# A change to a kernel

A Trainium2 kernel in Tile for eight cores. Each change is traced through the code before it is run; then its result is given, and at the end why.

## The inputs

From the reference program:

~~~python
kernel_name = 'mk_recurrent_d1_jaxref_r4_32292f'
~~~

The reference program's inputs, by name, type and shape, before any split over the cores:

~~~text
L0_attn_x: bfloat16 [1, 4096, 256]
L0_attn_ln_gamma: bfloat16 [256]
L0_attn_ln_beta: bfloat16 [256]
L0_attn_W_up: bfloat16 [256, 256]
L0_attn_b_up: bfloat16 [256]
L0_attn_conv_w: bfloat16 [128, 1, 3]
L0_attn_conv_b: bfloat16 [128]
L0_attn_W_delta: bfloat16 [128, 128]
L0_attn_b_delta: bfloat16 [128]
L0_attn_W_B: bfloat16 [128, 64]
L0_attn_W_C: bfloat16 [128, 64]
L0_attn_A_log: bfloat16 [128, 64]
L0_attn_D: bfloat16 [128]
L0_attn_W_down: bfloat16 [128, 256]
L0_attn_b_down: bfloat16 [256]
L0_ffn_gate: bfloat16 [256, 8]
L0_ffn_experts_w1: bfloat16 [8, 256, 1024]
L0_ffn_experts_w2: bfloat16 [8, 1024, 256]
L0_ffn_experts_w3: bfloat16 [8, 256, 1024]
~~~

## The kernel

This version passes the check below.

~~~python
import numpy as np
import ml_dtypes
from contextlib import ExitStack
from concourse import mybir, bass
F = mybir.dt.float32
B = mybir.dt.bfloat16
U32 = mybir.dt.uint32
A = mybir.ActivationFunctionType
O = mybir.AluOpType
ET = mybir.EngineType
G = [list(range(8))]
CAP = 160
NE = 8
BF = ml_dtypes.bfloat16
EPS = 1e-5
def input_shard_spec():
    return {"L0_attn_A_log": (("core_a", "core_b", "hbm"), None)}
def _consts():
    ident = np.eye(128)
    tri = (np.arange(128)[:, None] < np.arange(128)[None, :]).astype(np.float64)
    ones = np.ones((128, 128))
    sely = np.zeros((128, 8, 16))
    selb = np.zeros((64, 8, 128))
    for j in range(8):
        for dd in range(2):
            sely[dd * 64:(dd + 1) * 64, j, 2 * j + dd] = 1
            for q in range(4):
                selb[q * 16 + 2 * j + dd, j, dd * 64:(dd + 1) * 64] = 1
    iota = np.broadcast_to(np.arange(CAP), (128, CAP))
    c = np.concatenate([ident, tri, ones, sely.reshape(128, -1), iota], axis=1)
    return c.astype(BF), selb.reshape(64, -1).astype(BF)
def kernel(tc, ins, outs):
    nc = tc.nc
    x = ins["L0_attn_x"]
    cb_np, selb_np = _consts()
    cb_d = nc.inline_tensor(cb_np, name="cbf")
    selb_d = nc.inline_tensor(selb_np, name="selbd")
    slot = np.stack([np.arange(128), 128 + np.arange(128) % 32], axis=1)
    fconst = np.concatenate(
        [np.eye(128), np.broadcast_to(np.arange(8), (128, 8)), slot], axis=1
    ).astype(np.float32)
    cf_d = nc.inline_tensor(fconst, name="cf32")
    mask_np = np.ones((8, 128), np.float32)
    mask_np[0] = 0
    mask_d = nc.inline_tensor(mask_np, name="hmask")
    with ExitStack() as st:
        cp = st.enter_context(tc.sbuf_pool(name="cp", bufs=1))
        wp = st.enter_context(tc.sbuf_pool(name="wp", bufs=3))
        xp = st.enter_context(tc.sbuf_pool(name="xp", bufs=1))
        fst = ExitStack()
        st1 = ExitStack()
        tp = fst.enter_context(tc.sbuf_pool(name="tp", bufs=1))
        ps = st.enter_context(tc.psum_pool(name="ps", bufs=1))
        dp = st.enter_context(tc.tile_pool(name="dr", bufs=1, space=bass.MemoryType.DRAM))
        st.enter_context(tc.manual_schedule(engines={ET.Activation, ET.SP, ET.Pool, ET.DVE, ET.PE}))
        nc.scalar.preload_act_table_set("natural_log_exp_and_others")
        def bank2(name):
            return ps.tile([128, 2, 512], F, name=name, tag="Gp", bufs=3)
        pid = nc.sync.partition_id()
        xt = cp.tile([128, 6, 256], B, name="xt")
        nc.vector.memset(xt[:, 1, :], 0.0)
        nc.vector.memset(xt[:, 5, :], 0.0)
        xr = x[0].rearrange("(p r q) h -> r q p h", p=4, r=8, q=128)
        xq = x[0].rearrange("(t q) h -> t q h", q=128)
        xh = x[0, 7 * 128:31 * 128].rearrange("(p r q) h -> r p q h", p=3, r=8, q=128)
        nc.sync.dma_start(out=xt[:, 0, :], in_=xr[bass.ds(pid, 1), :, 0, :].rearrange("o q h -> (o q) h"))
        nc.sync.dma_start(out=xt[0:2, 1, :], in_=xq[bass.ds((pid + 31) % 32, 1), 126:128, :].rearrange("o q h -> (o q) h"))
        nc.sync.dma_start(out=xt[:, 2:5, :], in_=xr[bass.ds(pid, 1), :, 1:4, :].rearrange("o q p h -> (o q) p h"))
        for p in range(3):
            nc.sync.dma_start(out=xt[2 * p:2 * p + 2, 5, :], in_=xh[bass.ds(pid, 1), p, 126:128, :].rearrange("o q h -> (o q) h"))
        hm = cp.tile([128, 1], F, name="hm")
        nc.sync.dma_start(out=hm[:], in_=mask_d[bass.ds(pid, 1), :].rearrange("o q -> q o"))
        wup = tp.tile([128, 2, 256], B, name="wup")
        nc.scalar.dma_start(out=wup[:], in_=ins["L0_attn_W_up"].rearrange("(k p) d -> p k d", p=128))
        gam = cp.tile([128, 2], B, name="gam")
        bet = cp.tile([128, 2], B, name="bet")
        bup = cp.tile([128, 2], B, name="bup")
        nc.scalar.dma_start(out=gam[:], in_=ins["L0_attn_ln_gamma"].rearrange("(k p) -> p k", p=128))
        nc.scalar.dma_start(out=bet[:], in_=ins["L0_attn_ln_beta"].rearrange("(k p) -> p k", p=128))
        nc.scalar.dma_start(out=bup[:], in_=ins["L0_attn_b_up"].rearrange("(k p) -> p k", p=128))
        cf = cp.tile([128, 138], F, name="cf")
        nc.gpsimd.dma_start(out=cf[:], in_=cf_d[:, :])
        identf = cf[:, 0:128]
        iota8 = cf[:, 128:136]
        slotid = cf[:, 136:138]
        vec = cp.tile([128, 6], B, name="vec")
        nc.scalar.dma_start(out=vec[:, 0:3], in_=ins["L0_attn_conv_w"].rearrange("d o k -> d (o k)"))
        for i, nm in enumerate(("L0_attn_conv_b", "L0_attn_b_delta", "L0_attn_D")):
            (nc.gpsimd if i else nc.scalar).dma_start(out=vec[:, 3 + i:4 + i], in_=ins[nm].rearrange("(p o) -> p o", o=1))
        wdl = cp.tile([128, 128], B, name="wdl")
        nc.gpsimd.dma_start(out=wdl[:], in_=ins["L0_attn_W_delta"][:, :])
        wb2 = cp.tile([128, 2, 64], B, name="wb2")
        wc2 = cp.tile([128, 2, 64], B, name="wc2")
        nc.gpsimd.dma_start(out=wb2[:, 0, :], in_=ins["L0_attn_W_B"][:, :])
        nc.gpsimd.dma_start(out=wc2[:, 0, :], in_=ins["L0_attn_W_C"][:, :])
        selbt = cp.tile([64, 8, 128], B, name="selbt")
        nc.sync.dma_start(out=selbt[:], in_=selb_d[:, :].rearrange("p (j c) -> p j c", j=8))
        cb = cp.tile([128, 3 * 128 + 128 + CAP], B, name="cb")
        nc.sync.dma_start(out=cb[:], in_=cb_d[:, :])
        ident = cb[:, 0:128]
        tri = cb[:, 128:256]
        ones = cb[:, 256:384]
        sely = cb[:, 384:512].rearrange("p (j c) -> p j c", j=8)
        iota = cb[:, 512:512 + CAP]
        gtb = cp.tile([128, 2, 8], B, name="gtb")
        nc.sync.dma_start(out=gtb[:], in_=ins["L0_ffn_gate"].rearrange("(k p) e -> p k e", p=128))
        alog = tp.tile([8, 128], B, name="alog")
        nc.sync.dma_start(out=alog[:], in_=ins["L0_attn_A_log"].rearrange("(j dd) n -> j (dd n)", dd=2))
        w1t, w3t, w2t = {}, {}, {}
        def load_13(e):
            w1t[e] = wp.tile([128, 2, 1024], B, name="w1", tag="w1")
            w3t[e] = wp.tile([128, 2, 1024], B, name="w3", tag="w3")
            nc.sync.dma_start(out=w1t[e][:], in_=ins["L0_ffn_experts_w1"][e].rearrange("(k p) i -> p k i", p=128))
            nc.sync.dma_start(out=w3t[e][:], in_=ins["L0_ffn_experts_w3"][e].rearrange("(k p) i -> p k i", p=128))
        def load_2(e):
            w2t[e] = wp.tile([128, 8, 256], B, name="w2", tag="w2")
            nc.sync.dma_start(out=w2t[e][:], in_=ins["L0_ffn_experts_w2"][e].rearrange("(c p) h -> p c h", p=128))
        def load_w(e):
            if e < NE:
                load_13(e)
                load_2(e)
        eps = cp.tile([128, 2], F, name="eps")
        nc.vector.memset(eps[:, 0:1], EPS)
        nc.vector.memset(eps[:, 1:2], EPS * EPS)
        for h in (wb2, wc2):
            nc.gpsimd.tensor_copy(out=h[:, 1, :], in_=h[:, 0, :])
        st6 = cp.tile([128, 6, 6], F, name="st6")
        mv = cp.tile([128, 6, 2], F, name="mv")
        lnw = cp.tile([128, 6], F, name="lnw")
        rs12 = cp.tile([128, 6], F, name="rs12")
        nb12 = cp.tile([128, 6], F, name="nb12")
        yn = tp.tile([128, 6, 256], F, name="yn")
        def ln(s0, s1):
            for t in range(s0, s1):
                nc.vector.bn_stats(out=st6[:, t, :], in_=xt[:, t, :])
            for t in range(s0, s1):
                nc.vector.bn_aggr(out=mv[:, t, :], in_=st6[:, t, :])
        def ln_act(s0, s1):
            sl = slice(s0, s1)
            nc.scalar.activation(out=lnw[:, sl], in_=mv[:, sl, 1], func=A.Ln, bias=eps[:, 1:2], scale=1.0 + EPS)
            nc.scalar.activation(out=rs12[:, sl], in_=lnw[:, sl], func=A.Exp, scale=-0.5)
        def ln_norm(s0, s1, eng):
            sl = slice(s0, s1)
            nc.vector.scalar_tensor_tensor(out=nb12[:, sl], in0=mv[:, sl, 0], scalar=-1.0, in1=rs12[:, sl], op0=O.mult, op1=O.mult)
            for t in range(s0, s1):
                eng.tensor_scalar(out=yn[:, t, :], in0=xt[:, t, :], scalar1=rs12[:, t:t + 1], scalar2=nb12[:, t:t + 1], op0=O.mult, op1=O.add)
        ln(0, 2)
        ln_act(0, 2)
        gamf = cp.tile([128, 2], F, name="gamf")
        nc.vector.tensor_copy(out=gamf[:], in_=gam[:])
        wupg = cp.tile([128, 2, 256], B, name="wupg")
        for k in range(2):
            nc.vector.tensor_scalar(out=wupg[:, k, :], in0=wup[:, k, :], scalar1=gamf[:, k:k + 1], scalar2=None, op0=O.mult)
        ln_norm(0, 2, nc.vector)
        pm = ps.tile([128, 2], F, name="pm", tag="M")
        for c in range(2):
            for k in range(2):
                nc.tensor.matmul(pm[:, c:c + 1], lhsT=wup[:, k, c * 128:(c + 1) * 128], rhs=bet[:, k:k + 1], start=k == 0, stop=k == 1)
        bias_up = cp.tile([128, 2], F, name="bias_up")
        nc.vector.tensor_tensor(out=bias_up[:], in0=pm[:], in1=bup[:], op=O.add)
        vf = cp.tile([128, 6], F, name="vf")
        nc.vector.tensor_copy(out=vf[:], in_=vec[:])
        yn32 = tp.tile([128, 2, 4, 128], F, name="yn32")
        ub = cp.tile([128, 4, 128], B, name="ub")
        yb, dlt, dud, dlt_c, dud_c = {}, [], [], {}, {}
        B2 = [cp.tile([128, 8, 128], B, name=f"B2_{p}") for p in range(4)]
        C2 = [cp.tile([128, 8, 128], B, name=f"C2_{p}") for p in range(4)]
        fr = {}
        ylo = tp.tile([128, 2, 4, 128], B, name="ylo")
        def front_up(g, p0, n, slots, hs):
            y2 = bank2("yT")
            yT = [y2[:, k, 0:130 * n].rearrange("p (a b) -> p a b", a=n) for k in range(2)]
            for k in range(2):
                nc.tensor.transpose(yT[k][:, :, 0:2], yn[0:2 * n, hs, k * 128:(k + 1) * 128], identf[0:2 * n, 0:2 * n])
                for i, s in enumerate(slots):
                    nc.tensor.transpose(yT[k][:, i, 2:130], yn[:, s, k * 128:(k + 1) * 128], identf)
            ynb = cp.tile([128, 2, n, 130], B, name=f"ynb{g}")
            yb[g] = ynb
            nc.vector.tensor_copy(out=ynb[:, 0], in_=yT[0])
            nc.scalar.activation(out=ynb[:, 1], in_=yT[1], func=A.Copy)
            for k in range(2):
                nc.scalar.activation(out=yn32[:, k, p0:p0 + n], in_=yT[k][:, :, 2:130], func=A.Copy)
        def front_lo(g, p0, n):
            nc.gpsimd.tensor_tensor(out=ylo[:, :, p0:p0 + n], in0=yn32[:, :, p0:p0 + n], in1=yb[g][:, :, :, 2:130], op=O.subtract)
        def front_conv(g, p0, n):
            ynb = yb[g]
            lp = bank2("lp")[:, 0, 0:130 * n].rearrange("p (a b) -> p a b", a=n)
            for k in range(2):
                nc.tensor.matmul(lp, lhsT=wupg[:, k, 0:128], rhs=ynb[:, k], start=k == 0, stop=k == 1)
            fr[g, 3] = lp
        def front_conv2(g, p0, n):
            lp = fr[g, 3]
            lf = tp.tile([128, n, 130], F, name=f"lf{g}")
            c1 = tp.tile([128, n, 128], F, name=f"c1{g}")
            fr[g, 4] = (lf, c1)
            if g == 1:
                nc.scalar.activation(out=lf[:], in_=lp, func=A.Identity, bias=bias_up[:, 0:1])
                nc.scalar.activation(out=c1[:], in_=lf[:, :, 2:130], func=A.Identity, scale=vf[:, 2:3], bias=vf[:, 3:4])
        def front_conv3(g, p0, n):
            lp = fr[g, 3]
            lf, c1 = fr[g, 4]
            if g == 0:
                nc.vector.tensor_scalar(out=lf[:], in0=lp, scalar1=bias_up[:, 0:1], scalar2=None, op0=O.add)
                nc.vector.tensor_scalar(out=lf[:, 0, 0:2], in0=lf[:, 0, 0:2], scalar1=hm[:], scalar2=None, op0=O.mult)
                nc.vector.tensor_scalar(out=c1[:], in0=lf[:, :, 2:130], scalar1=vf[:, 2:3], scalar2=vf[:, 3:4], op0=O.mult, op1=O.add)
            nc.vector.scalar_tensor_tensor(out=c1[:], in0=lf[:, :, 1:129], scalar=vf[:, 1:2], in1=c1[:], op0=O.mult, op1=O.add)
            nc.vector.scalar_tensor_tensor(out=c1[:], in0=lf[:, :, 0:128], scalar=vf[:, 0:1], in1=c1[:], op0=O.mult, op1=O.add)
            eu = tp.tile([128, n, 128], F, name=f"eu{g}")
            nc.vector.tensor_scalar(out=eu[:], in0=c1[:], scalar1=-80.0, scalar2=None, op0=O.max)
            nc.scalar.activation(out=eu[:], in_=eu[:], func=A.Exp, scale=-1.0)
            nc.scalar.activation(out=eu[:], in_=eu[:], func=A.Ln, bias=1.0)
            nc.scalar.activation(out=eu[:], in_=eu[:], func=A.Exp, scale=-1.0)
            fr[g, 0] = (c1, eu)
        def front_u(g, p0, n):
            c1, eu = fr[g, 0]
            u = ub[:, p0:p0 + n, :]
            nc.vector.tensor_tensor(out=u, in0=c1[:], in1=eu[:], op=O.mult)
        def front_delta(g, p0, n):
            u = ub[:, p0:p0 + n, :]
            z2 = bank2("zb")
            z3 = bank2("zc")
            zd, bps = (z2[:, k, 0:128 * n].rearrange("p (a b) -> p a b", a=n) for k in range(2))
            cps = z3[:, 0, 0:128 * n].rearrange("p (a b) -> p a b", a=n)
            nc.tensor.matmul(zd, lhsT=wdl[:], rhs=u, start=True, stop=True)
            nc.tensor.matmul(bps, lhsT=wb2[:].rearrange("p a b -> p (a b)"), rhs=u, start=True, stop=True)
            nc.tensor.matmul(cps, lhsT=wc2[:].rearrange("p a b -> p (a b)"), rhs=u, start=True, stop=True)
            fr[g, 2] = (zd, bps, cps)
        def front_delta2(g, p0, n):
            u = ub[:, p0:p0 + n, :]
            zd, bps, cps = fr[g, 2]
            az = tp.tile([128, n, 128], F, name=f"az{g}")
            nc.scalar.activation(out=az[:], in_=zd, func=A.Abs, bias=vf[:, 4:5])
            nc.scalar.activation(out=az[:], in_=az[:], func=A.Exp, scale=-1.0)
            nc.scalar.activation(out=az[:], in_=az[:], func=A.Ln, bias=1.0)
            dlf = tp.tile([128, n, 128], F, name=f"dlf{g}")
            b2l = tp.tile([128, n, 128], B, name=f"b2l{g}")
            if g == 1:
                nc.scalar.activation(out=dlf[:], in_=zd, func=A.Relu, bias=vf[:, 4:5])
                nc.scalar.activation(out=b2l[:], in_=bps, func=A.Copy)
            else:
                nc.vector.tensor_scalar(out=dlf[:], in0=zd, scalar1=vf[:, 4:5], scalar2=0.0, op0=O.add, op1=O.max)
                nc.vector.tensor_copy(out=b2l[:], in_=bps)
            c2l = tp.tile([128, n, 128], B, name=f"c2l{g}")
            nc.scalar.activation(out=c2l[:], in_=cps, func=A.Copy)
            nc.vector.tensor_tensor(out=dlf[:], in0=dlf[:], in1=az[:], op=O.add)
            dul = tp.tile([128, n, 128], B, name=f"dul{g}")
            nc.vector.tensor_tensor(out=dul[:], in0=dlf[:], in1=u, op=O.mult)
            hl = tp.tile([128, 2, n, 128], B, name=f"hl{g}")
            nc.vector.tensor_copy(out=hl[:, 0], in_=dlf[:])
            nc.vector.tensor_tensor(out=hl[:, 1], in0=dlf[:], in1=hl[:, 0], op=O.subtract)
            fr[g, 1] = (b2l, c2l, dul, hl)
        exd = {}
        dus = tp.tile([16, 1, 8, 128], B, name="dus")
        for g, (p0, n) in enumerate(((0, 1), (1, 3))):
            exd[g] = (cp.tile([64, n, 8, 128], B, name=f"dlt{g}"), dp.tile([16, n, 8, 128], B, name=f"dud{g}"))
            for i in range(n):
                dlt_c[p0 + i] = (exd[g][0], i)
                dud_c[p0 + i] = (exd[g][1], i)
        def ex_outs(g, p0, n):
            return ([dus[:]] if g == 0 else []) + [exd[g][0][:], exd[g][1][:]] + [B2[p][:] for p in range(p0, p0 + n)] + [C2[p][:] for p in range(p0, p0 + n)]
        def ex_send(cc, g, p0, n):
            dl_t, du_t = exd[g]
            b2l, c2l, dul, hl = fr[g, 1]
            pat = "R (S a) q c -> S a q R c"
            S = cc.sems
            i1 = 0
            ib, ic = [], []
            def bc(i):
                ib.append(cc.remote_dma_broadcast_einops(B2[p0 + i][:], b2l[:, i], remote_sem=S[2 + 2 * i], repeat="R p c -> S p R c"))
                ic.append(cc.remote_dma_broadcast_einops(C2[p0 + i][:], c2l[:, i], remote_sem=S[3 + 2 * i], repeat="R p c -> S p R c"))
            if g == 0:
                bc(0)
            for q in range(4):
                i1 += cc.remote_dma_broadcast_einops(dl_t[16 * q:16 * q + 16], hl[:, q % 2], remote_sem=S[1], rearrange=pat)
            if g == 0:
                i2 = cc.remote_dma_broadcast_einops(dus[:], dul[:], remote_sem=S[4], rearrange=pat)
            i0 = cc.remote_dma_broadcast_einops(du_t[:], dul[:], remote_sem=S[0], rearrange=pat)
            if g == 1:
                for i in range(n):
                    bc(i)
            cc.wait_inc(S[0], i0, acquire=[du_t[:]])
            cc.wait_inc(S[1], i1, acquire=[dl_t[:]])
            if g == 0:
                cc.wait_inc(S[4], i2, acquire=[dus[:]])
            for i in range(n):
                cc.wait_inc(S[2 + 2 * i], ib[i], acquire=[B2[p0 + i][:]])
                cc.wait_inc(S[3 + 2 * i], ic[i], acquire=[C2[p0 + i][:]])
        with tc.collective(replica_groups=G, shared_outs=ex_outs(0, 0, 1), sems=5) as cc:
            front_up(0, 0, 1, [0], 1)
            ln(2, 4)
            front_conv(0, 0, 1)
            front_conv2(0, 0, 1)
            front_conv3(0, 0, 1)
            ln(4, 6)
            ln_act(2, 6)
            front_u(0, 0, 1)
            ln_norm(2, 6, nc.gpsimd)
            front_delta(0, 0, 1)
            front_delta2(0, 0, 1)
            ex_send(cc, 0, 0, 1)
        pa = ps.tile([128, 8], B, name="pa", tag="M")
        nc.tensor.transpose(pa[:, 0:8], alog[:], ident[0:8, 0:8])
        aneg = cp.tile([128, 8], F, name="aneg")
        nc.scalar.activation(out=aneg[:], in_=pa[:], func=A.Exp)
        nc.vector.tensor_scalar(out=aneg[:], in0=aneg[:], scalar1=-1.0, scalar2=None, op0=O.mult)
        last = cp.tile([128, 8], F, name="last")
        dub, dAs, ypsd, bs = {}, {}, {}, {}
        def load_du(p, q):
            du_t, i = dud_c[p]
            t = xp.tile([128, 2, 1024], B, name="dub", tag="dub", bufs=4)
            dub[p, q] = t
            for dd in range(2):
                src = du_t[:].rearrange("(j dd) q r c -> dd q j (r c)", dd=2)[dd:dd + 1, i, 2 * q:2 * q + 2, :]
                nc.sync.dma_start(out=t[64 * dd:64 * dd + 64], in_=src.broadcast_to((64, 2, 1024)))
        def ex(s):
            p, j = divmod(s, 8)
            dl_t, i = dlt_c[p]
            dA = xp.tile([128, 1024], F, name="dA", tag="dA", bufs=7)
            dAs[s] = dA
            dl = bank2("dl")
            for hh in range(2):
                nc.tensor.matmul(dl[:, hh, :], lhsT=selbt[32 * hh:32 * hh + 32, j, :], rhs=dl_t[32 * hh:32 * hh + 32, i, 4 * hh:4 * hh + 4, :],
                                 start=True, stop=True, tile_position=(32 * hh, 0))
            nc.scalar.activation(out=dA[:], in_=dl[:].rearrange("p a b -> p (a b)"), func=A.Exp, scale=aneg[:, j:j + 1])
        def bstep(s):
            p, j = divmod(s, 8)
            b = xp.tile([128, 1024], B, name="b", tag="b", bufs=4)
            bs[s] = b
            if s < 1:
                t = bank2("dup")
                for hh in range(2):
                    nc.tensor.matmul(t[:, hh, :], lhsT=selbt[0:16, j, :], rhs=dus[:, 0, 4 * hh:4 * hh + 4, :], start=True, stop=True)
                nc.vector.tensor_tensor(out=b[:], in0=B2[p][:].rearrange("p a b -> p (a b)"), in1=t[:].rearrange("p a b -> p (a b)"), op=O.mult)
                return
            nc.gpsimd.tensor_tensor(out=b[:], in0=B2[p][:].rearrange("p a b -> p (a b)"), in1=dub[p, j // 2][:, j % 2, :], op=O.mult)
        hs, chs = {}, {}
        PCH = (4, 5, 6, 8, 10, 11, 12, 14, 16, 17, 18, 20, 22, 23, 25, 27)
        def hstep(s):
            p, j = divmod(s, 8)
            h = xp.tile([128, 1024], B, name="h", tag="h", bufs=3)
            hs[s] = h
            nc.vector.tensor_tensor_scan(out=h[:], data0=dAs[s][:], data1=bs[s][:], initial=0.0 if p == 0 else last[:, j:j + 1], op0=O.mult, op1=O.add)
        def chstep(s):
            p, j = divmod(s, 8)
            h = hs[s]
            if p < 3:
                nc.vector.tensor_copy(out=last[:, j:j + 1], in_=h[:, 1023:1024])
            ch = xp.tile([128, 1024], B, name="ch", tag="ch", bufs=3)
            chs[s] = ch
            eng = nc.gpsimd if s in PCH else nc.vector
            eng.tensor_tensor(out=ch[:], in0=C2[p][:].rearrange("p a b -> p (a b)"), in1=h[:], op=O.mult)
        def ystep(s):
            p, j = divmod(s, 8)
            if j == 0:
                ypsd[p] = ps.tile([128, 512], F, name="yps", tag="M" if p % 2 else "Y", bufs=1)
            for hh in range(2):
                nc.tensor.matmul(ypsd[p][32 * hh:32 * hh + 16, :], lhsT=sely[:, j, :], rhs=chs[s][:, hh * 512:(hh + 1) * 512],
                                 start=j == 0, stop=j == 7, tile_position=(0, 32 * hh))
        nex, nb, nl = [0], [0], [0]
        ysb, yT_in = {}, {}
        def yevac(p):
            y = xp.tile([16, 8, 128], B, name="ysb", tag="ysb", bufs=1)
            for hh in range(2):
                if p == 3 and hh == 1:
                    nc.vector.tensor_copy(out=y[:, 4:8, :], in_=ypsd[p][32:48, :].rearrange("p (a b) -> p a b", a=4))
                    continue
                nc.scalar.activation(out=y[:, 4 * hh:4 * hh + 4, :], in_=ypsd[p][32 * hh:32 * hh + 16, :].rearrange("p (a b) -> p a b", a=4), func=A.Copy)
            ysb[p] = y
        def LD(k=1):
            for _ in range(k):
                if nl[0] < 16:
                    load_du(nl[0] // 4, nl[0] % 4)
                    nl[0] += 1
        def E(k=1):
            for _ in range(k):
                if nex[0] < 32:
                    ex(nex[0])
                    nex[0] += 1
        def bpre(k):
            while nb[0] < min(32, k):
                bstep(nb[0])
                nb[0] += 1
        def slot(s, nE=0, units=(), pe=(), mid=(), b=3):
            if s % 2 == 1 and s > 2:
                LD()
            bpre(s + b)
            if s < 32:
                hstep(s)
            for u in units:
                unit_mm(*u)
            E(nE)
            if 11 <= s < 28 and s % 8 == 3:
                yevac(s // 8 - 1)
            if 0 <= s - 3 < 32:
                ystep(s - 3)
            for f in pe:
                f()
            if 0 <= s - 1 < 32:
                chstep(s - 1)
            if 11 <= s < 28 and s % 8 == 3:
                send_y(s // 8 - 1)
            for u in units:
                unit_hid(*u)
            for f in mid:
                f()
        def send_y(p):
            yr = cp.tile([128, 128], B, name=f"yr{p}")
            with tc.collective(replica_groups=G, shared_outs=[yr[:]], sems=1) as cc:
                i = cc.remote_dma_broadcast_einops(yr[:], ysb[p][:], remote_sem=cc.sems[0], rearrange="R a S c -> S (R a) c")
                cc.wait_inc(cc.sems[0], i, acquire=[yr[:]])
            yT_in[p] = yr
        load_w(0)
        LD(4)
        load_w(1)
        load_w(2)
        TS = [0, 2, 3, 4]
        cc1 = st1.enter_context(tc.collective(replica_groups=G, shared_outs=ex_outs(1, 1, 3), sems=8))
        front_up(1, 1, 3, [2, 3, 4], 5)
        front_lo(0, 0, 1)
        front_lo(1, 1, 3)
        E(1)
        bpre(1)
        front_conv(1, 1, 3)
        front_conv2(1, 1, 3)
        E(1)
        slot(0, 0, mid=(lambda: front_conv3(1, 1, 3), lambda: bpre(2)), b=1)
        lg = ps.tile([128, 4, 8], F, name="lg", tag="M")
        for p in range(4):
            for k in range(2):
                hi = yb[0][:, k, 0, 2:130] if p == 0 else yb[1][:, k, p - 1, 2:130]
                nc.tensor.matmul(lg[:, p, :], lhsT=hi, rhs=gtb[:, k, :], start=k == 0, stop=False)
                nc.tensor.matmul(lg[:, p, :], lhsT=ylo[:, k, p, :], rhs=gtb[:, k, :], start=False, stop=k == 1)
        lnv = cp.tile([128, 6], F, name="lnv")
        rstd1 = cp.tile([128, 6], F, name="rstd1")
        std2 = cp.tile([128, 6], F, name="std2")
        nc.scalar.activation(out=lnv[:], in_=mv[:, :, 1], func=A.Ln, bias=eps[:, 0:1])
        nc.scalar.activation(out=rstd1[:], in_=lnv[:], func=A.Exp, scale=-0.5)
        nc.scalar.activation(out=std2[:], in_=lnw[:], func=A.Exp, scale=0.5)
        nb1 = cp.tile([128, 6], F, name="nb1")
        nc.vector.scalar_tensor_tensor(out=nb1[:], in0=mv[:, :, 0], scalar=-1.0, in1=rstd1[:], op0=O.mult, op1=O.mult)
        xnb = cp.tile([128, 4, 256], B, name="xnb")
        for p in range(4):
            s = TS[p]
            nc.gpsimd.tensor_scalar(out=xnb[:, p, :], in0=xt[:, s, :], scalar1=rstd1[:, s:s + 1], scalar2=nb1[:, s:s + 1], op0=O.mult, op1=O.add)
        E(1)
        slot(1, 0, b=2)
        front_u(1, 1, 3)
        front_delta(1, 1, 3)
        nc.vector.tensor_tensor(out=std2[:], in0=std2[:], in1=rstd1[:], op=O.mult)
        L = lg
        m8 = cp.tile([128, 4, 8], F, name="m8")
        ix = cp.tile([128, 4, 8], U32, name="ix")
        for p in range(4):
            nc.vector.max(out=m8[:, p, :], in_=L[:, p, :])
            nc.vector.max_index(out=ix[:, p, :], in_max=m8[:, p, :], in_values=L[:, p, :])
        ixf = cp.tile([128, 4, 2], F, name="ixf")
        nc.vector.tensor_copy(out=ixf[:], in_=ix[:, :, 0:2])
        oh = [cp.tile([128, 4, 8], F, name=f"oh{i}") for i in range(2)]
        i8b = iota8.unsqueeze(1).broadcast_to((128, 4, 8))
        for i in range(2):
            nc.vector.tensor_tensor(out=oh[i][:], in0=i8b, in1=ixf[:, :, i:i + 1].broadcast_to((128, 4, 8)), op=O.is_equal)
        sel = cp.tile([128, 4, 8], B, name="sel")
        nc.vector.tensor_tensor(out=sel[:], in0=oh[0][:], in1=oh[1][:], op=O.add)
        dm = cp.tile([128, 4], F, name="dm")
        nc.vector.tensor_tensor(out=dm[:], in0=m8[:, :, 1], in1=m8[:, :, 0], op=O.subtract)
        nc.vector.tensor_tensor(out=dm[:, 0:1], in0=dm[:, 0:1], in1=std2[:, 0:1], op=O.mult)
        nc.vector.tensor_tensor(out=dm[:, 1:4], in0=dm[:, 1:4], in1=std2[:, 2:5], op=O.mult)
        w12 = cp.tile([128, 2, 4], F, name="w12")
        e2 = cp.tile([128, 4], F, name="e2")
        nc.scalar.activation(out=e2[:], in_=dm[:], func=A.Exp)
        pp = ps.tile([128, 4, 8], F, name="pp", tag="M")
        for p in range(4):
            for p2 in range(p + 1):
                nc.tensor.matmul(pp[:, p, :], lhsT=tri if p2 == p else ones, rhs=sel[:, p2, :], start=p2 == 0, stop=p2 == p)
        slot(2, 0, b=3)
        front_delta2(1, 1, 3)
        E(1)
        bpre(7)
        ex_send(cc1, 1, 1, 3)
        st1.close()
        nc.vector.tensor_scalar(out=w12[:, 0, :], in0=e2[:], scalar1=1.0, scalar2=None, op0=O.add)
        nc.vector.reciprocal(out=w12[:, 0, :], in_=w12[:, 0, :])
        nc.vector.tensor_tensor(out=w12[:, 1, :], in0=e2[:], in1=w12[:, 0, :], op=O.mult)
        for i in range(2):
            nc.vector.tensor_tensor(out=oh[i][:], in0=oh[i][:], in1=w12[:, i, :].unsqueeze(2).broadcast_to((128, 4, 8)), op=O.mult)
        tokw = cp.tile([128, 4, 8], F, name="tokw")
        nc.vector.tensor_tensor(out=tokw[:], in0=oh[0][:], in1=oh[1][:], op=O.add)
        pos = cp.tile([128, 4, 8], F, name="pos")
        nc.vector.scalar_tensor_tensor(out=pos[:], in0=pp[:], scalar=1.0, in1=sel[:], op0=O.add, op1=O.mult)
        nc.vector.tensor_scalar(out=pos[:], in0=pos[:], scalar1=-1.0, scalar2=None, op0=O.add)
        slot(3, 2)
        tokwb = cp.tile([128, 4, 8], B, name="tokwb")
        nc.vector.tensor_copy(out=tokwb[:], in_=tokw[:])
        posd = dp.tile([32, 128], B, name="posd")
        ptp = ps.tile([32, 128], F, name="ptp", tag="M")
        nc.tensor.transpose(ptp[:], pos[:].rearrange("p a b -> p (a b)"), identf)
        ptb = cp.tile([32, 128], B, name="ptb")
        nc.vector.tensor_copy(out=ptb[:], in_=ptp[:])
        sr = cp.tile([128, 4, 128], B, name="sr")
        us = cp.tile([128, 4, 128], B, name="us")
        def right():
            rp = bank2("rp")[:, 0, :].rearrange("p (a b) -> p a b", a=4)
            for g, (a, b) in enumerate(((0, 1), (1, 4))):
                for k in range(2):
                    nc.tensor.matmul(rp[:, a:b, :], lhsT=wupg[:, k, 128:256], rhs=yb[g][:, k, :, 2:130], start=k == 0, stop=k == 1)
            nc.scalar.activation(out=sr[:], in_=rp, func=A.Silu, bias=bias_up[:, 1:2])
        def mkus():
            nc.vector.scalar_tensor_tensor(out=us[:], in0=ub[:], scalar=vf[:, 5:6], in1=sr[:], op0=O.mult, op1=O.mult)
        fst.close()
        sp = st.enter_context(tc.sbuf_pool(name="sp", bufs=1, reuse_waits="tile"))
        PT = sp.tile([128, NE, 2, 4, 128], B, name="PT")
        eo = sp.tile([128, NE, 2, 256], B, name="eo")
        wsf = cp.tile([128, NE, 2], F, name="wsf")
        xg, hid = {}, {}
        UN = [(0, 1, 2), (3, 4, 5), (6, 7)]
        Pd = {}
        def mkP(e):
            P = sp.tile([128, 4, CAP], B, name="P", tag="P", bufs=2)
            for p in range(4):
                nc.vector.tensor_scalar(out=P[:, p, :], in0=iota, scalar1=pos[:, p, e:e + 1], scalar2=None, op0=O.is_equal)
            Pd[e] = P
        def gather(e):
            P = Pd[e]
            xgw = bank2("xgp")[:, 0, :]
            xgp = xgw[:, 0:2 * CAP].rearrange("p (a b) -> p a b", a=2)
            wsp = xgw[:, 2 * CAP:2 * CAP + 2]
            for hk in range(2):
                for p in range(4):
                    nc.tensor.matmul(xgp[:, hk, :], lhsT=xnb[:, p, hk * 128:(hk + 1) * 128], rhs=P[:, p, :], start=p == 0, stop=p == 3)
            xg[e] = sp.tile([128, 2, CAP], B, name="xg", tag="xg", bufs=2)
            for p in range(4):
                nc.tensor.matmul(wsp[:, 0:1], lhsT=P[:, p, 0:128], rhs=tokwb[:, p, e:e + 1], start=p == 0, stop=p == 3)
            for p in range(4):
                for c in range(4):
                    nc.tensor.matmul(wsp[32 * c:32 * c + 32, 1:2], lhsT=P[:, p, 128:160], rhs=tokwb[:, p, e:e + 1], start=p == 0, stop=p == 3, tile_position=(0, 32 * c))
            nc.scalar.activation(out=xg[e][:], in_=xgp, func=A.Copy)
            nc.scalar.activation(out=wsf[:, e, :], in_=wsp, func=A.Copy)
            hid[e] = sp.tile([128, 8, CAP], B, name="hid", tag="hid", bufs=2)
        upd = {}
        def unit_mm(e, i):
            ics = UN[i]
            n = len(ics)
            gu = bank2("gu")
            gp, up = (gu[:, k, 0:3 * CAP].rearrange("p (a b) -> p a b", a=3) for k in range(2))
            for dst, w in ((gp, w1t[e]), (up, w3t[e])):
                for a, ic in enumerate(ics):
                    for k in range(2):
                        nc.tensor.matmul(dst[:, a, :], lhsT=w[:, k, ic * 128:(ic + 1) * 128], rhs=xg[e][:, k, :], start=k == 0, stop=k == 1)
            sg = sp.tile([128, 3, CAP], B, name="sg", tag="sg", bufs=2)
            nc.scalar.activation(out=sg[:, 0:n], in_=gp[:, 0:n], func=A.Silu)
            upd[e, i] = (sg, up)
        def unit_hid(e, i):
            ics = UN[i]
            n = len(ics)
            sg, up = upd.pop((e, i))
            nc.vector.tensor_tensor(out=hid[e][:, ics[0]:ics[0] + n, :], in0=sg[:, 0:n], in1=up[:, 0:n], op=O.mult)
        def down(e):
            ep = bank2("ep")
            for ic in range(8):
                nc.tensor.matmul(ep[:, 0, 0:256], lhsT=hid[e][:, ic, 0:128], rhs=w2t[e][:, ic, :], start=ic == 0, stop=ic == 7)
            for h in range(2):
                for c in range(4):
                    nc.tensor.matmul(ep[32 * c:32 * c + 32, 1, 0:256], lhsT=hid[e][:, 4 * h + c, 128:160], rhs=w2t[e][:, 4 * h + c, :], start=h == 0, stop=h == 1, tile_position=(0, 32 * c))
            for b in range(2):
                nc.scalar.activation(out=eo[:, e, b, :], in_=ep[:, b, 0:256], func=A.Copy, scale=wsf[:, e, b:b + 1])
        def mkPT(e):
            for b in range(2):
                nc.vector.tensor_scalar(out=PT[:, e, b], in0=posB[:, :, e, :], scalar1=slotid[:, b:b + 1], scalar2=None, op0=O.is_equal)
        gb = sp.tile([128, 4, 256], B, name="gb")
        def mkzero():
            nc.gpsimd.memset(ffx[:], 0.0)
        fpt = []
        def combine(*es):
            def run():
                if not fpt:
                    fpt.append(bank2("fp"))
                    for a in range(2):
                        nc.tensor.matmul(fpt[0][:, a, :], lhsT=ident, rhs=ffx[:, 2 * a:2 * a + 2, :].rearrange("p a b -> p (a b)"), start=True, stop=False)
                fp = fpt[0][:].rearrange("p a (b c) -> p (a b) c", b=2)
                for e in es:
                    for p in range(4):
                        for b in range(2):
                            nc.tensor.matmul(fp[:, p, :], lhsT=PT[:, e, b, p, :], rhs=eo[:, e, b, :], start=False, stop=False)
            return run
        def combine_end():
            fp = fpt[0][:].rearrange("p a (b c) -> p (a b) c", b=2)
            for a in range(2):
                nc.tensor.matmul(fpt[0][:, a, :], lhsT=ident, rhs=ffx[:, 2 * a:2 * a + 2, :].rearrange("p a b -> p (a b)"), start=False, stop=True)
            nc.scalar.activation(out=gb[:], in_=fp, func=A.Silu)
        fin = {}
        def final_a(ps_):
            n = len(ps_)
            sl = slice(ps_[0], ps_[0] + n)
            op = bank2("op")[:].rearrange("p a (b c) -> p (a b) c", b=2)
            fin[n] = op
            gts = []
            for p in ps_:
                gt = sp.tile([128, 128], B, name=f"gt{p}")
                nc.vector.tensor_tensor(out=gt[:], in0=yT_in[p][:], in1=sr[:, p], op=O.mult)
                gts.append(gt)
            for i, p in enumerate(ps_):
                nc.tensor.matmul(op[:, i, :], lhsT=us[:, p], rhs=wdn[:], start=True, stop=False)
                nc.tensor.matmul(op[:, i, :], lhsT=ident, rhs=xnb[:, p, :], start=False, stop=False)
                nc.tensor.matmul(op[:, i, :], lhsT=ones[0:1, :], rhs=bdn[:], start=False, stop=False)
                nc.tensor.matmul(op[:, i, :], lhsT=gts[i][:], rhs=wdn[:], start=False, stop=True)
        def final_b(ps_, evs, cc, sems):
            n = len(ps_)
            sl = slice(ps_[0], ps_[0] + n)
            of = sp.tile([128, n, 256], F, name=f"of{n}")
            ob = sp.tile([128, n, 256], B, name=f"ob{n}")
            nc.vector.tensor_tensor(out=of[:], in0=fin[n][:, 0:n], in1=gb[:, sl, :], op=O.mult)
            xs = xt[:, TS[ps_[0]], :].unsqueeze(1) if n == 1 else None
            if n == 1:
                nc.vector.tensor_tensor(out=ob[:], in0=of[:], in1=xs, op=O.add)
            else:
                nc.vector.tensor_tensor(out=ob[:, 0], in0=of[:, 0], in1=xt[:, 0, :], op=O.add)
                nc.vector.tensor_tensor(out=ob[:, 1:3], in0=of[:, 1:3], in1=xt[:, 2:4, :], op=O.add)
            inc = [cc.remote_dma_broadcast_einops(ev[:], ob[:, i], remote_sem=sems[i], repeat="R p c -> S p R c") for i, ev in enumerate(evs)]
            for i, ev in enumerate(evs):
                cc.wait_inc(sems[i], inc[i], acquire=[ev[:]])
        def store(ps_, evs):
            for p, ev in zip(ps_, evs):
                nc.sync.dma_start(out=outs[0][0].rearrange("(p r q) h -> p q r h", p=4, r=8)[p], in_=ev[:])
        wdn = cp.tile([128, 256], B, name="wdn")
        nc.sync.dma_start(out=wdn[:], in_=ins["L0_attn_W_down"][:, :])
        bdn = cp.tile([1, 256], B, name="bdn")
        nc.sync.dma_start(out=bdn[:], in_=ins["L0_attn_b_down"].rearrange("(o h) -> o h", o=1))
        def W(s0, e0, first=(), mid=()):
            slot(s0, 0, ((e0, 0), (e0, 1), (e0, 2)), pe=first, mid=mid)
            if e0 + 3 < NE:
                load_13(e0 + 3)
            slot(s0 + 1, 0, ((e0 + 1, 0), (e0 + 1, 1), (e0 + 1, 2)), pe=(dn(e0),))
            if e0 + 4 < NE:
                load_13(e0 + 4)
        def dn(e):
            def run():
                down(e)
                if e + 3 < NE:
                    load_2(e + 3)
            return run
        def ga(e):
            return lambda: gather(e)
        def mp(*es):
            return lambda: [mkP(e) for e in es if e < NE]
        def pt(*es):
            return lambda: [mkPT(e) for e in es]
        ffx = sp.tile([128, 4, 256], B, name="ffx")
        posB = sp.tile([128, 4, 8, 128], B, name="posB")
        def ldpos():
            nc.scalar.dma_start(out=posd[:], in_=ptb[:])
            nc.sync.dma_start(out=posB[:], in_=posd[:].rearrange("(o p e) c -> o p e c", o=1, p=4).broadcast_to((128, 4, 8, 128)))
        mkP(0)
        mkP(1)
        slot(4, 3, pe=(ga(0), ga(1)))
        W(5, 0, (right,), (mkus,))
        slot(7, 2, pe=(dn(1), ldpos), mid=(mp(2),))
        slot(8, 1, pe=(ga(2),), mid=(mp(3),))
        slot(9, 2, pe=(ga(3),))
        W(10, 2)
        slot(12, 2, pe=(dn(3),), mid=(mp(4),))
        slot(13, 1, pe=(ga(4),), mid=(mp(5), pt(0)))
        slot(14, 2, pe=(ga(5),), mid=(pt(1),))
        W(15, 4)
        slot(17, 2, pe=(dn(5),), mid=(mp(6),))
        slot(18, 1, pe=(ga(6),), mid=(mp(7), pt(2)))
        slot(19, 2, pe=(ga(7),), mid=(pt(3),))
        W(20, 6, (), (mkzero,))
        slot(22, 2, pe=(dn(7), combine(0, 1)), mid=(pt(4), pt(5)))
        slot(23, 2, pe=(combine(2, 3),), mid=(pt(6),))
        slot(24, 2, pe=(combine(4, 5),), mid=(pt(7),))
        slot(25, 2, pe=(combine(6, 7),))
        slot(26, 2, pe=())
        slot(27, 2, pe=(combine_end,))
        evs = [wp.tile([128, 8, 256], B, name="w2", tag="w2") for _ in range(3)] + [wp.tile([128, 8, 256], B, name="w1", tag="w1")]
        yr3 = cp.tile([128, 128], B, name="yr3")
        with tc.collective(replica_groups=G, shared_outs=[yr3[:]] + [ev[:] for ev in evs], sems=5) as cc:
            slot(28, mid=(lambda: final_a((0, 1, 2)),))
            slot(29, mid=(lambda: final_b((0, 1, 2), evs[0:3], cc, cc.sems[0:3]),))
            slot(30)
            slot(31)
            store((0, 1, 2), evs[0:3])
            slot(32)
            slot(33)
            slot(34)
            yevac(3)
            i = cc.remote_dma_broadcast_einops(yr3[:], ysb[3][:], remote_sem=cc.sems[4], rearrange="R a S c -> S (R a) c")
            cc.wait_inc(cc.sems[4], i, acquire=[yr3[:]])
            yT_in[3] = yr3
            final_a((3,))
            final_b((3,), evs[3:4], cc, cc.sems[3:4])
        store((3,), evs[3:4])
~~~

## The check

Each version is built for the chip and then run in the instruction-level simulator with its race detector on. The run must end, and the outputs must be finite and agree with the reference within bounds. A version can fail by a data race, a semaphore race, a deadlock, NaN or inf, wrong values, a read of memory that it has not written, or a refusal by the build. The simulator fills memory that was never written with NaN and refuses most reads of bytes that still belong to an earlier tile. Tile gives a tile its slot at its first write; tiles of one tag take their slots in the order in which the code first writes them, while other ready work may be reordered; a deadlock over slots is found when the kernel is built. The race detector takes semaphore waits and drains, with what follows from them, as order. Queue order serves between TensorE's matmuls and transposes, except in the row-tile case below; on another engine it does not order a compute instruction's write after an earlier compute instruction's read, whatever the distance. It also counts as data races, when nothing orders them, two engines on one PSUM bank and 32-partition quadrant, reads included; two matmuls from different row tiles of one tiling mode into one bank and quadrant; and two Pool instructions in which different Q7 cores both read or both write the same 16 partitions, the cores being counted from each operand's start partition. A wait on an engine's compute instruction covers its earlier compute instructions. Most reads of SBUF or PSUM bytes last written under another tensor's name are refused, padding included.

## Change 1, to the kernel above

~~~diff
--- before.py
+++ after.py
@@ -472,6 +472,9 @@
         for p in range(4):
             for p2 in range(p + 1):
                 nc.tensor.matmul(pp[:, p, :], lhsT=tri if p2 == p else ones, rhs=sel[:, p2, :], start=p2 == 0, stop=p2 == p)
+        cntp = ps.tile([128, 8], F, name="cntp", tag="M")
+        for p in range(4):
+            nc.tensor.matmul(cntp[:], lhsT=ones, rhs=sel[:, p, :], start=p == 0, stop=p == 3)
         slot(2, 0, b=3)
         front_delta2(1, 1, 3)
         E(1)
@@ -488,6 +491,9 @@
         pos = cp.tile([128, 4, 8], F, name="pos")
         nc.vector.scalar_tensor_tensor(out=pos[:], in0=pp[:], scalar=1.0, in1=sel[:], op0=O.add, op1=O.mult)
         nc.vector.tensor_scalar(out=pos[:], in0=pos[:], scalar1=-1.0, scalar2=None, op0=O.add)
+        cnt = cp.tile([1, 9], mybir.dt.int32, name="cnt")
+        nc.vector.tensor_copy(out=cnt[:, 0:8], in_=cntp[0:1, :])
+        nc.vector.tensor_reduce(out=cnt[:, 8:9], in_=cntp[0:1, :], op=O.max, axis=mybir.AxisListType.X)
         slot(3, 2)
         tokwb = cp.tile([128, 4, 8], B, name="tokwb")
         nc.vector.tensor_copy(out=tokwb[:], in_=tokw[:])
@@ -587,6 +593,60 @@
             for a in range(2):
                 nc.tensor.matmul(fpt[0][:, a, :], lhsT=ident, rhs=ffx[:, 2 * a:2 * a + 2, :].rearrange("p a b -> p (a b)"), start=False, stop=True)
             nc.scalar.activation(out=gb[:], in_=fp, func=A.Silu)
+        def overflow(e, c):
+            posk = sp.tile([128, 4], F, name="posk")
+            nc.vector.tensor_scalar(out=posk[:], in0=pos[:, :, e], scalar1=-float(CAP + 128 * c), scalar2=None, op0=O.add)
+            P = sp.tile([128, 4, CAP], B, name="P", tag="P", bufs=2)
+            for p in range(4):
+                nc.vector.tensor_scalar(out=P[:, p, 0:128], in0=iota[:, 0:128], scalar1=posk[:, p:p + 1], scalar2=None, op0=O.is_equal)
+            w1 = wp.tile([128, 2, 1024], B, name="w1", tag="w1")
+            w3 = wp.tile([128, 2, 1024], B, name="w3", tag="w3")
+            w2 = wp.tile([128, 8, 256], B, name="w2", tag="w2")
+            nc.sync.dma_start(out=w1[:], in_=ins["L0_ffn_experts_w1"][e].rearrange("(k p) i -> p k i", p=128))
+            nc.sync.dma_start(out=w3[:], in_=ins["L0_ffn_experts_w3"][e].rearrange("(k p) i -> p k i", p=128))
+            nc.sync.dma_start(out=w2[:], in_=ins["L0_ffn_experts_w2"][e].rearrange("(c p) h -> p c h", p=128))
+            t = bank2("oxg")
+            for hk in range(2):
+                for p in range(4):
+                    nc.tensor.matmul(t[:, 0, 128 * hk:128 * hk + 128], lhsT=xnb[:, p, hk * 128:(hk + 1) * 128], rhs=P[:, p, 0:128], start=p == 0, stop=p == 3)
+            for p in range(4):
+                nc.tensor.matmul(t[:, 0, 256:257], lhsT=P[:, p, 0:128], rhs=tokwb[:, p, e:e + 1], start=p == 0, stop=p == 3)
+            for p in range(4):
+                nc.tensor.matmul(t[:, 1, 128 * p:128 * p + 128], lhsT=P[:, p, 0:128], rhs=ident, start=True, stop=True)
+            xo = sp.tile([128, 2, CAP], B, name="xg", tag="xg", bufs=2)
+            wso = sp.tile([128, 1], F, name="wso")
+            nc.scalar.activation(out=xo[:, :, 0:128], in_=t[:, 0, 0:256].rearrange("p (a b) -> p a b", a=2), func=A.Copy)
+            nc.scalar.activation(out=wso[:], in_=t[:, 0, 256:257], func=A.Copy)
+            po = sp.tile([128, 4, CAP], B, name="P", tag="P", bufs=2)
+            nc.scalar.activation(out=po[:, :, 0:128], in_=t[:, 1, :].rearrange("p (a b) -> p a b", a=4), func=A.Copy)
+            ho = sp.tile([128, 8, CAP], B, name="hid", tag="hid", bufs=2)
+            for ics in UN:
+                n = len(ics)
+                gu = bank2("ogu")
+                for k2, w in enumerate((w1, w3)):
+                    for a, ic in enumerate(ics):
+                        for k in range(2):
+                            nc.tensor.matmul(gu[:, k2, 128 * a:128 * a + 128], lhsT=w[:, k, ic * 128:(ic + 1) * 128], rhs=xo[:, k, 0:128], start=k == 0, stop=k == 1)
+                sg = sp.tile([128, 3, CAP], B, name="sg", tag="sg", bufs=2)
+                g3 = gu[:, :, 0:128 * n].rearrange("p k (a b) -> p k a b", a=n)
+                nc.scalar.activation(out=sg[:, 0:n, 0:128], in_=g3[:, 0], func=A.Silu)
+                nc.vector.tensor_tensor(out=ho[:, ics[0]:ics[0] + n, 0:128], in0=sg[:, 0:n, 0:128], in1=g3[:, 1], op=O.mult)
+            ep = bank2("oep")
+            for ic in range(8):
+                nc.tensor.matmul(ep[:, 0, 0:256], lhsT=ho[:, ic, 0:128], rhs=w2[:, ic, :], start=ic == 0, stop=ic == 7)
+            eoo = sp.tile([128, 256], B, name="eoo")
+            nc.scalar.activation(out=eoo[:], in_=ep[:, 0, 0:256], func=A.Copy, scale=wso[:])
+            cm = bank2("ocm")[:].rearrange("p a (b c) -> p (a b) c", b=2)
+            for p in range(4):
+                nc.tensor.matmul(cm[:, p, :], lhsT=po[:, p, 0:128], rhs=eoo[:], start=True, stop=True)
+            nc.vector.tensor_tensor(out=ffx[:], in0=ffx[:], in1=cm, op=O.add)
+        def overflows():
+            with tc.If(nmax > CAP):
+                for e in range(NE):
+                    ne = nc.values_load(cnt[0:1, e:e + 1], min_val=0, max_val=512)
+                    for c in range(3):
+                        with tc.If(ne > CAP + 128 * c):
+                            overflow(e, c)
         fin = {}
         def final_a(ps_):
             n = len(ps_)
@@ -649,6 +709,7 @@
         def ldpos():
             nc.scalar.dma_start(out=posd[:], in_=ptb[:])
             nc.sync.dma_start(out=posB[:], in_=posd[:].rearrange("(o p e) c -> o p e c", o=1, p=4).broadcast_to((128, 4, 8, 128)))
+        nmax = nc.values_load(cnt[0:1, 8:9], min_val=0, max_val=512)
         mkP(0)
         mkP(1)
         slot(4, 3, pe=(ga(0), ga(1)))
@@ -670,6 +731,7 @@
         slot(24, 2, pe=(combine(4, 5),), mid=(pt(7),))
         slot(25, 2, pe=(combine(6, 7),))
         slot(26, 2, pe=())
+        overflows()
         slot(27, 2, pe=(combine_end,))
         evs = [wp.tile([128, 8, 256], B, name="w2", tag="w2") for _ in range(3)] + [wp.tile([128, 8, 256], B, name="w1", tag="w1")]
         yr3 = cp.tile([128, 128], B, name="yr3")
~~~

### Trace

1. Hunks in order.
 - H1: new PSUM tile `cntp` [128,8] F, tag "M" (pool `bufs=1`), four matmuls with `ones`/`sel`, placed before `slot(2, 0, b=3)`.
 - H2: `cnt` [1,9] int32 in `cp`; a DVE copy and a DVE max-reduce from `cntp[0:1, :]`.
 - H3: `overflow(e, c)` and `overflows()`: tags P, xg, hid, sg, w1, w3, w2, Gp; new tiles `posk`, `wso`, `eoo`; adds into `ffx`; nested `tc.If`.
 - H4: `nmax = nc.values_load(cnt[0:1, 8:9] ...)` before `mkP(0)`.
 - H5: `overflows()` between `slot(26...)` and `slot(27, 2, pe=(combine_end,))`.

2. H1, the M slot. Tag "M" has one slot. `pp` is written just before `cntp` but read only later, by `scalar_tensor_tensor(out=pos[:], in0=pp[:] ...)`. So the first `cntp` matmul waits for a DVE instruction that the code writes further down. Every engine is in `manual_schedule`, so PE stops there in program order. Question: does DVE, before `pos`, need PE work queued behind `cntp`?

3. PE work behind `cntp` and ahead of `pos` in the code: `slot(2, 0, b=3)` has nE=0 and `ystep(-1)` is skipped, so it has none. `front_delta2` has no matmul. `E(1)` is ex(3), because the three earlier `E(1)` calls made ex(0), ex(1) and ex(2). Thus only ex(3)'s two matmuls and its ACT Exp are delayed.

4. DVE work from there to `pos`:
 - hstep(2) reads dAs[2], from ex(2), ahead of `cntp` on PE, and bs[2], already issued by `bpre(3)` in slot(1).
 - chstep(1) reads hs[1].
 - `front_delta2(1,...)` reads `zd`, `bps`, `cps`, whose matmuls in `front_delta` precede `pp`, and ACT results placed ahead of ex(3)'s Exp.
 - `w12` reads `e2`, an ACT Exp ahead of slot(2).

 None needs ex(3). Pool: `bpre(5)` makes b3 and b4; b4 reuses b0, freed by hstep(0). `bpre(7)` makes b5 and b6; b6 reuses b2, freed by hstep(2). `ex_send` needs `b2l`, `c2l`, `dul`, `hl`, all from `front_delta2`. So DVE reaches `pos`, `pp` is freed, and `cntp` runs. There is no cycle in the instructions. How `st1.close()` is emitted is not printed, but no printed DVE operand between it and `pos` comes from a later PE instruction.

5. The following M tile: `ptp` waits for `cntp`, whose two readers follow `pos` on DVE and precede slot(3). The PE work before `ptp` in slot(3) is ex(4), ex(5) and ystep(0), the last on tag "Y". ystep(8), the first `yps` on M, comes in slot 11. This closes. PSUM stays at 3×2 + 1 + 1 = 8 banks.

6. Count values. `ones` transposed times `sel[:, p, :]`, summed over p=0..3, gives each expert's token count on every row, at most 512, exact in fp32. The copy and max read one PSUM input each on DVE, which is legal, and write int32 to SBUF. Could the reduce meet the low-precision check? The operation is a max, which accumulates no rounding; the check's text is not printed, so a small doubt stays.

7. H4: `cnt` is written in full, columns 0..7 and 8, before the load. Each engine that takes the register waits for DVE's reduce. That reduce depends on work before the load on every queue, so no cycle arises. The bounds 0..512 hold.

8. Space. New: `cnt` 36 B, `posk` 16, `wso` 4, `eoo` 512; with padding to 32 B that is 64+32+32+512 = 640 B. Existing late phase: cp 44864; wp 3×3×4096 = 36864; xp 16384+28672+8192+6144+6144+2048 = 67584; sp 54912. The sum is 204224, and 204864 with the change, against about 212992 usable by the Trainium skill's SBUF page (224 KiB less 16 KiB). It fits by about 8 KB.

9. `overflow` slots. `fpt[0]` holds one of three Gp slots from slot 22 to `combine_end`. Two remain. `oxg` is freed by the xo, wso and po copies; three `ogu`, then `oep` and `ocm` follow, each freed by ACT or DVE in the same call without needing a later Gp tile. P has two slots: the call's `P`, then `po`; the next call's `P` waits on PE reads already queued. xg, hid and sg have two each. w1, w3, w2 have three each, all earlier users done by dn(7). `posk`, `wso`, `eoo` have one each, with their last reader inside the call. None waits on anything after the block.

10. PSUM flags. In `oxg` bank 0 the groups 0:128, 128:256 and 256:257 run one after another, each complete before the next start. The Trainium skill's PSUM page says a starting matmul clears the bits of the whole bank, not the data, so finished sums survive. Bank 1 and `ocm` use single-matmul groups. The `fp` group is open meanwhile, but in its own two banks, which no overflow tile can share while it lives.

11. Unwritten bytes. P columns 128:160 are unwritten and unread. `xo[:, k, 0:128]`, `ho[:, ic, 0:128]`, `sg[:, 0:n, 0:128]` and `po[:, p, 0:128]` are written over exactly those columns before being read. UN covers ic 0..7 with n=3,3,2.

12. Arithmetic. For c=0,1,2 the chunks start at positions 160, 288, 416 and cover through 543, beyond 511. Unselected tokens have pos −1, so posk is negative and matches no iota entry. `iota` values 0..127 are exact in bf16. `P` has tokens on partitions; the identity matmul gives its transpose, so `po` as lhsT sends slot rows back to tokens. The weight `wso` is applied once.

13. `ffx`. `mkzero` clears it in slot 20; `combine(0, 1)` in slot 22 adds the zero with start=True. Overflow then adds into it on DVE, and `combine_end` adds the updated value. Suspicion: is ffx counted twice? No: the first read comes before `overflows()` and sees zero. If the branch is not taken, the values equal the old ones.

14. The branch itself. Tiles first written in the If are never read outside it; `ffx` is initialised before it. Semaphores across a skipped branch are generated by Tile. `evs` take wp slots afterwards and are shared outputs, acquired after the block. Cores may differ in `nmax`, but no remote DMA sits inside the If. How the builder combines If with `manual_schedule` is not printed.

15. Weighing. The riskiest new access is `cntp` taking `pp`'s only slot before `pp` is read; it closes because the `pos` instruction and everything DVE does before it need no PE work beyond `pp`. The remaining doubts are builder behaviour for the If and the int32 max. The forecast is that the change passes.

Verdict before the run: it passes the check (chance of passing: 66 in 100).

### Result

The version deadlocked.

~~~text
concourse.bass_interp.DeadlockException: Deadlock detected!
Tile oxg_1929 (needed by I-1900, BassTileConditionalBlock from kernel.py::644) is waiting for a slot of tag 'Gp' of pool 'ps' (bufs=3); only 1 of that tag's slots is held (by fp_1752), but this control-flow block can't start until as many are free as its body uses.
If the tiles on a line above must be live at the same time, raise bufs= for their tag or give some of them another tag.
Core 0, ins I-4390, InstTensorTensor from kernel.py::335 deadlocked waiting for instruction I-1900, BassTileConditionalBlock from kernel.py::644 to start in instruction I-4390
Core 0, ins I-4392, InstTensorScalarPtr from kernel.py::342 deadlocked waiting for instruction I-1900, BassTileConditionalBlock from kernel.py::644 to start in instruction I-4392
Core 0, ins I-4394, InstActivation from kernel.py::367 deadlocked waiting for instruction I-1900, BassTileConditionalBlock from kernel.py::644 to start in instruction I-4394
Core 0, ins I-4395, InstActivation from kernel.py::367 deadlocked waiting for instruction I-4394, InstActivation from kernel.py::367 to start in instruction I-4395
Core 0, ins I-4397, InstMatmult from kernel.py::357 deadlocked waiting for instruction I-1900, BassTileConditionalBlock from kernel.py::644 to start in instruction I-4397
Core 0, ins I-4398, InstMatmult from kernel.py::357 deadlocked waiting for instruction I-4397, InstMatmult from kernel.py::357 to start in instruction I-4398
Core 0, ins I-4399, InstMatmult from kernel.py::594 deadlocked waiting for instruction I-3455, InstTensorTensor from kernel.py::642 to complete in instruction I-4399
Core 0, ins I-4399, InstMatmult from kernel.py::594 deadlocked waiting for instruction I-2423, InstTensorTensor from kernel.py::642 to complete in instruction I-4399
Core 0, ins I-4399, InstMatmult from kernels/tile_own
~~~

## Trying a fix

The block I-1900 is the outer `with tc.If(nmax > CAP):` in `overflows()`. Its `oxg_1929` needs tag Gp, which has three slots. `combine(0, 1)` in slot 22 first writes `fp_1752`, which stays held until `combine_end` in slot 27, behind the block. The body runs through `oxg`, three `ogu`, `oep` and `ocm`, evidently needing all three slots, and two are free. `combine_end` (I-4399) waits for the `ffx` add, I-3455, so neither side can go first. The added `overflows()` call sets it off. The message is cut after that. A repair can start `fp` behind the block. The opening matmuls would then read the updated `ffx`, and `combine_end` would add it again, so they need a zero operand of their own.

~~~diff
--- before.py
+++ after.py
@@ -574,6 +574,8 @@
                 nc.vector.tensor_scalar(out=PT[:, e, b], in0=posB[:, :, e, :], scalar1=slotid[:, b:b + 1], scalar2=None, op0=O.is_equal)
         gb = sp.tile([128, 4, 256], B, name="gb")
+        ffz = sp.tile([128, 512], B, name="ffz")
         def mkzero():
             nc.gpsimd.memset(ffx[:], 0.0)
+            nc.gpsimd.memset(ffz[:], 0.0)
         fpt = []
         def combine(*es):
@@ -582,5 +584,5 @@
                     fpt.append(bank2("fp"))
                     for a in range(2):
-                        nc.tensor.matmul(fpt[0][:, a, :], lhsT=ident, rhs=ffx[:, 2 * a:2 * a + 2, :].rearrange("p a b -> p (a b)"), start=True, stop=False)
+                        nc.tensor.matmul(fpt[0][:, a, :], lhsT=ident, rhs=ffz[:], start=True, stop=False)
                 fp = fpt[0][:].rearrange("p a (b c) -> p (a b) c", b=2)
                 for e in es:
@@ -727,11 +729,11 @@
         slot(19, 2, pe=(ga(7),), mid=(pt(3),))
         W(20, 6, (), (mkzero,))
-        slot(22, 2, pe=(dn(7), combine(0, 1)), mid=(pt(4), pt(5)))
-        slot(23, 2, pe=(combine(2, 3),), mid=(pt(6),))
-        slot(24, 2, pe=(combine(4, 5),), mid=(pt(7),))
-        slot(25, 2, pe=(combine(6, 7),))
+        slot(22, 2, pe=(dn(7),), mid=(pt(4), pt(5)))
+        slot(23, 2, mid=(pt(6),))
+        slot(24, 2, mid=(pt(7),))
+        slot(25, 2)
         slot(26, 2, pe=())
         overflows()
-        slot(27, 2, pe=(combine_end,))
+        slot(27, 2, pe=(combine(*range(NE)), combine_end))
         evs = [wp.tile([128, 8, 256], B, name="w2", tag="w2") for _ in range(3)] + [wp.tile([128, 8, 256], B, name="w1", tag="w1")]
         yr3 = cp.tile([128, 128], B, name="yr3")
~~~

At the block every earlier Gp tile has its last reader ahead of it, so all three slots come free, and `fp` is written and released inside slot 27. `PT` and `eo` have single tiles that nothing overwrites, so the later combines read the same values. `ffz` adds 1024 bytes to 204864, still under 212992. The overflow sum enters once. The remaining risk is a second fault behind the block, in the nested If or its registers. Chance of passing: 77 in 100.

The patched version passed the check.

The run confirms that the block can start once no Gp tile is held across it, and it showed no second fault; the patched version was not run on a chip. The patch cures the fault. It moves the combining matmuls out of slots 22 to 25, so that all of them now stand in slot 27. The `ffz` operand was not tested apart from the move. Whether the run took an overflow branch is not printed.

## Why change 1 failed

The overflow block starts as a unit: the slots that its body uses have to be free before it begins. That rule comes from the message itself, "can't start until as many are free as its body uses". Two free slots were too few, so with `bufs=3` the body counts for all three, a number that the message does not print. The kernel at the top has the same long-lived `fp`, but no conditional block beside it.

On a chip. The build stops while the instructions are being ordered, so no program exists and nothing reaches a chip.

The trace in hindsight. Step 9 is where the forecast failed. It rightly noted that `fpt[0]` holds one of three slots until `combine_end` and that two remain, but then said "None waits on anything after the block". It recycled the slots tile by tile, as in straight-line code, and never asked whether an If needs its slots before it begins. `fp` being open across `overflows()` was the thing to test. Step 13 had the other half: `combine_end` reads the `ffx` that the block updates. Its finding that `ffx` is not counted twice rested on the first read coming before the block, so moving that read behind the block called for the zero operand `ffz`.

Step 14 left the interplay of If and `manual_schedule` as unprinted, and step 15 ranked the wrong place first, the `cntp` slot. Nothing in the printed part of the message concerns tag M or the int32 max, and the patched version keeps both. The sum in step 8 recounts correctly.

To carry over. When a change adds a `tc.If` whose body first-writes tiles of a tag, compare the body's slots for that tag with those still held across the block by tiles released only after it; passing a slot from one tile to the next inside the body did not bring the demand at its start down to the two free slots here, while first writing the long-lived tile behind the block left all the slots free for it.
